# A change to a kernel

A Trainium2 kernel in Tile for eight cores. Each change is traced through the code before it is run; then its result is given, and at the end why.

## The inputs

From the reference program:

~~~python
kernel_name = 'mk_decoder_postln_d1_seqx_r8_6158b8'
~~~

The reference program's inputs, by name, type and shape, before any split over the cores:

~~~text
x: bfloat16 [32, 64, 128]
ctx_1024: bfloat16 [32, 64, 128]
L0_attn_in_proj_w: bfloat16 [384, 128]
L0_attn_in_proj_b: bfloat16 [384]
L0_attn_out_proj_w: bfloat16 [128, 128]
L0_attn_out_proj_b: bfloat16 [128]
L0_xattn_Wq: bfloat16 [128, 128]
L0_xattn_bq: bfloat16 [128]
L0_xattn_Wk: bfloat16 [128, 128]
L0_xattn_bk: bfloat16 [128]
L0_xattn_Wv: bfloat16 [128, 128]
L0_xattn_bv: bfloat16 [128]
L0_xattn_Wo: bfloat16 [128, 128]
L0_xattn_bo: bfloat16 [128]
L0_ffn_sW1: bfloat16 [1, 128, 512]
L0_ffn_sb1: bfloat16 [1, 512]
L0_ffn_sW2: bfloat16 [1, 512, 128]
L0_ffn_sb2: bfloat16 [1, 128]
L0_ffn_rW1: bfloat16 [15, 128, 256]
L0_ffn_rb1: bfloat16 [15, 256]
L0_ffn_rW2: bfloat16 [15, 256, 128]
L0_ffn_rb2: bfloat16 [15, 128]
L0_ffn_gW: bfloat16 [128, 15]
L0_ffn_gb: bfloat16 [15]
~~~

## The kernel

This version passes the check below.

~~~python
from concourse import mybir
import numpy as np
import ml_dtypes
AF = mybir.ActivationFunctionType
ALU = mybir.AluOpType
AX = mybir.AxisListType
BF = mybir.dt.bfloat16
F32 = mybir.dt.float32
EPS = 1e-5
def input_shard_spec():
    ax = ("core_a", "core_b", "hbm")
    return {"x": (None, ax, None), "ctx_1024": (ax, None, None)}
def _consts():
    p = np.arange(128)
    ident = np.eye(128)
    maskq = ((p[:, None] % 32) // 8 == np.arange(4)[None, :]).astype(np.float64)
    sel = np.zeros((128, 8, 32))
    for g in range(4):
        for b in range(8):
            sel[32 * g + b, b, :] = -1.0
    res = np.eye(128)
    res[0:127, 127] = -1.0
    res[127, :] = 0.0
    parts = [ident, maskq, -ident, sel.reshape(128, 256), res, 2.0 * res]
    return np.concatenate(parts, axis=1).astype(ml_dtypes.bfloat16)
def kernel(tc, ins, outs):
    with tc.manual_schedule():
        _body(tc, ins, outs)
def _body(tc, ins, outs):
    nc = tc.nc
    out = outs[0]
    V, A, G, SP = nc.vector, nc.scalar, nc.gpsimd, nc.sync
    def mm(o, l, r, start=True, stop=True, tp=None):
        return nc.tensor.matmul(o, lhsT=l, rhs=r, start=start, stop=stop, skip_group_check=True, tile_position=tp)
    T = nc.tensor.transpose
    cd = nc.inline_tensor(_consts(), name="kconsts")
    with tc.sbuf_pool(name="sb", bufs=1) as pool, tc.psum_pool(name="ps", bufs=1) as pp:
        def sb(name, shape, dt=BF):
            return pool.tile(shape, dt, name=name)
        def ps(name, shape, bank, dt=F32):
            return pp.tile(shape, dt, name=name, offset=2048 * bank)
        xs = sb("xs", [128, 2, 128])
        xv = ins["x"].rearrange("s (t b) e -> t b s e", t=2)
        ct = sb("ct", [128, 516])
        ws = sb("ws", [128, 3, 128])
        inb = sb("inb", [1, 384])
        cs = sb("cs", [128, 2, 128])
        wos = sb("wos", [128, 128])
        wx = sb("wx", [128, 2, 128])
        NW = 512 + 3840
        W = sb("W", [128, NW + 144])
        Wb = sb("Wb", [128, NW + 144])
        bxt = sb("bxt", [16, 4, 32])
        bv = sb("bv", [1, 128])
        wop = sb("wop", [128, 2, 8, 128])
        vxb = sb("vxb", [128, 2, 16, 2, 32])
        res = sb("res", [128, 2, 128])
        ob = sb("ob", [1, 128])
        rb2 = sb("rb2", [15, 128])
        w2s = sb("w2s", [128, 4, 128])
        w2r = sb("w2r", [128, 15, 2, 128])
        SP.dma_start(out=ws[:], in_=ins["L0_attn_in_proj_w"].rearrange("(k p) i -> p k i", p=128))
        A.dma_start(out=ct[:, 0:132], in_=cd[:, 0:132])
        A.dma_start(out=xs[:, 0, :], in_=xv[0])
        SP.dma_start(out=xs[:, 1, :], in_=xv[1])
        A.preload_act_table_set("natural_log_exp_and_others")
        SP.dma_start(out=inb[:], in_=ins["L0_attn_in_proj_b"][:].unsqueeze(0))
        SP.dma_start(out=ct[:, 132:516], in_=cd[:, 132:516])
        SP.dma_start(out=wos[:], in_=ins["L0_attn_out_proj_w"][:, :])
        SP.dma_start(out=cs[:], in_=ins["ctx_1024"].rearrange("n t e -> (n t) e").rearrange("(t p) e -> p t e", p=128))
        for i, k in enumerate(("k", "v")):
            SP.dma_start(out=wx[:, i, :], in_=ins["L0_xattn_W" + k][:, :])
        SP.dma_start(out=W[0:127, NW + 16:NW + 144], in_=ins["L0_xattn_Wq"][0:127, :])
        SP.dma_start(out=Wb[0:127, NW + 16:NW + 144], in_=ins["L0_xattn_Wq"][127:128, :].to_broadcast([127, 128]))
        SP.dma_start(out=W[0:127, 0:512], in_=ins["L0_ffn_sW1"][0, 0:127, :])
        SP.dma_start(out=Wb[0:127, 0:512], in_=ins["L0_ffn_sW1"][0, 127:128, :].to_broadcast([127, 512]))
        for e0, e1 in ((0, 7), (7, 15)):
            c = slice(512 + 256 * e0, 512 + 256 * e1)
            n = e1 - e0
            SP.dma_start(out=W[0:127, c].rearrange("d (e f) -> d e f", e=n),
                         in_=ins["L0_ffn_rW1"][e0:e1, 0:127, :].rearrange("e d f -> d e f"))
            SP.dma_start(out=Wb[0:127, c].rearrange("d (e f) -> d e f", e=n),
                         in_=ins["L0_ffn_rW1"][e0:e1, 127:128, :].rearrange("e d f -> d e f").to_broadcast([127, n, 256]))
        SP.dma_start(out=w2s[:], in_=ins["L0_ffn_sW2"][0].rearrange("(p k) d -> p k d", k=4))
        SP.dma_start(out=w2r[:], in_=ins["L0_ffn_rW2"].rearrange("e (p j) d -> p e j d", j=2))
        ones = sb("ones", [1, 256])
        V.memset(ones[:], 1.0)
        epst = sb("epst", [128, 1], F32)
        V.memset(epst[:], EPS)
        mhalf = sb("mhalf", [128, 1], F32)
        V.memset(mhalf[:], -0.5)
        nm = sb("nm", [128, 4, 32])
        V.memset(nm[:], 0.0)
        vX = sb("vX", [128, 2, 4, 4, 4, 9])
        V.memset(vX[:].rearrange("p a q h b c -> p (a q h b c)"), 0.0)
        for b4 in range(4):
            V.memset(vX[32 * b4:32 * b4 + 32, :, :, :, b4, 8:9].rearrange("p a q h c -> p (a q h) c"), 1.0)
        x1n = sb("x1n", [128, 2, 128])
        V.memset(x1n[:, :, 127:128], 1.0)
        x2n = [sb(f"x2n{p}", [128, 128]) for p in range(2)]
        for p in range(2):
            V.memset(x2n[p][:, 127:128], 1.0)
        V.memset(bxt[:], 0.0)
        wqp = sb("wqp", [128, 16, 32])
        G.memset(wqp[:], 0.0)
        V.memset(wop[:], 0.0)
        V.memset(vxb[:], 0.0)
        G.dma_start(out=ob[:], in_=ins["L0_attn_out_proj_b"][:].unsqueeze(0))
        G.dma_start(out=W[127:128, NW + 16:NW + 144], in_=ins["L0_xattn_bq"][:].unsqueeze(0))
        G.dma_start(out=Wb[127:128, NW + 16:NW + 144], in_=cd[127:128, 516:644])
        G.dma_start(out=bv[:], in_=ins["L0_xattn_bv"][:].unsqueeze(0))
        G.dma_start(out=bxt[:, :, 0:8], in_=ins["L0_xattn_bk"].rearrange("(c d) -> c d", d=8).unsqueeze(1).to_broadcast([16, 4, 8]))
        G.dma_start(out=res[0:127], in_=cd[0:127, 516:772].rearrange("p (a c) -> p a c", a=2))
        G.dma_start(out=res[127:128, 0, :], in_=ins["L0_xattn_bo"][:].unsqueeze(0))
        G.dma_start(out=res[127:128, 1, :], in_=ins["L0_ffn_sb2"][:, :])
        wo2 = ins["L0_xattn_Wo"].rearrange("(g c d) e -> g d c e", g=2, c=8)
        for g in range(2):
            for n2 in range(2):
                r = 64 * g + 32 * n2
                G.dma_start(out=wop[r:r + 8, n2, :, :], in_=wo2[g])
        G.dma_start(out=W[0:127, NW:NW + 15], in_=ins["L0_ffn_gW"][0:127, :])
        G.dma_start(out=Wb[0:127, NW:NW + 15], in_=ins["L0_ffn_gW"][127:128, :].to_broadcast([127, 15]))
        G.dma_start(out=W[127:128, NW:NW + 15], in_=ins["L0_ffn_gb"][:].unsqueeze(0))
        G.dma_start(out=W[127:128, 0:512], in_=ins["L0_ffn_sb1"][:, :])
        G.dma_start(out=W[127:128, 512:NW], in_=ins["L0_ffn_rb1"].rearrange("e f -> (e f)").unsqueeze(0))
        G.dma_start(out=rb2[:], in_=ins["L0_ffn_rb2"][:, :])
        def fold(a, b):
            V.tensor_tensor(W[0:127, a:b], W[0:127, a:b], Wb[0:127, a:b], ALU.subtract)
        ident = ct[:, 0:128]
        maskq = ct[:, 128:132]
        negi = ct[:, 132:260]
        sel = ct[:, 260:516]
        maskf = sb("maskf", [128, 4], F32)
        V.tensor_copy(maskf[:], maskq)
        xT = sb("xT", [128, 256])
        for t in range(2):
            pxT = ps(f"pxT{t}", [128, 128], 4 if t == 0 else 2, BF)
            T(pxT[:], xs[:, t, :], ident)
            V.tensor_copy(xT[:, 128 * t:128 * t + 128], pxT[:])
        pwT = ps("pwT", [128, 2, 128], 5, BF)
        pwV = ps("pwV", [128, 128], 3, BF)
        for k in range(2):
            T(pwT[:, k, :], ws[:, k, :], ident)
        T(pwV[:], ws[:, 2, :], ident)
        wT = sb("wT", [128, 3, 128])
        A.copy(wT[:, 0:2], pwT[:])
        V.tensor_copy(wT[:, 2], pwV[:])
        pQ = [ps(f"pQ{k}", [128, 256], 6 - k) for k in range(2)]
        pK = ps("pK", [128, 256], 7)
        pV = ps("pV", [128, 2, 128], 4)
        for t_, c in ((pQ[0], 0), (pQ[1], 0), (pK, 1)):
            mm(t_[:], inb[:, 128 * c:128 * c + 128], ones[:, 0:256], stop=False)
        for t_, c in ((pQ[0], 0), (pQ[1], 0), (pK, 1)):
            mm(t_[:], wT[:, c, :], xT[:], start=False)
        for bh in range(2):
            mm(pV[:, bh, :], ones[:, 0:128], inb[:, 256:384], start=(bh == 0), stop=False)
        for bh in range(2):
            mm(pV[:, bh, :], xT[:, 128 * bh:128 * bh + 128], wT[:, 2, :], start=False)
        kT = sb("kT", [128, 8, 32])
        qbd = sb("qbd", [128, 8, 4, 32])
        pQv = [t_[:].rearrange("p (b s) -> p b s", b=8) for t_ in pQ]
        qv = V.tensor_tensor(qbd[:, :, 0:2].rearrange("p b h s -> p h b s"),
                             pQv[0].unsqueeze(1).to_broadcast([128, 2, 8, 32]),
                             maskq[:, 0:2].unsqueeze(2).unsqueeze(3).to_broadcast([128, 2, 8, 32]), ALU.mult)
        for h in (2, 3):
            qa = A.activation(qbd[:, :, h], pQv[1], AF.Copy, scale=maskf[:, h:h + 1])
            tc.declare_no_dep(qa.ins, qv.ins, reason="disjoint heads")
        V.tensor_copy(kT[:].rearrange("p b s -> p (b s)"), pK[:])
        for b4 in range(4):
            r = slice(32 * b4, 32 * b4 + 32)
            A.copy(vX[r, :, :, :, b4, 0:8].rearrange("p a q h d -> p (a q h) d"), pV[r].rearrange("p a (g d) -> p (a g) d", d=8))
        pcT = ps("pcT", [128, 256], 3, BF)
        for t in range(2):
            T(pcT[:, 128 * t:128 * t + 128], cs[:, t, :], ident)
        cT = sb("cT", [128, 256])
        V.tensor_copy(cT[:], pcT[:])
        wop_perm = sb("wosp", [128, 4, 4, 8])
        V.tensor_copy(wop_perm[:], wos[:].rearrange("o (hq h d) -> o h hq d", hq=4, h=4))
        S1a = ps("S1a", [128, 4, 512], 0)
        for hq in range(4):
            r = slice(32 * hq, 32 * hq + 32)
            for b in range(8):
                mm(S1a[:, hq, 32 * b:32 * b + 32], qbd[r, b].rearrange("p h s -> p (h s)"), kT[r, b, :], tp=(32 * hq, 0))
        poW = ps("poW", [128, 128], 5, BF)
        T(poW[:], wop_perm[:].rearrange("o h q d -> o (h q d)"), ident)
        owT = sb("owT", [128, 128])
        A.copy(owT[:], poW[:])
        pVr = ps("pVr", [128, 2, 128], 6)
        for p in range(2):
            mm(pVr[:, p, :], cT[:, 128 * p:128 * p + 128], wx[:, 1, :], start=(p == 0), stop=False)
            mm(pVr[:, p, :], ones[:, 0:128], bv[:], start=False)
        vr = sb("vr", [128, 2, 128])
        A.copy(vr[:], pVr[:])
        vd = nc.dram_tensor("vscratch", [256, 128], BF)
        SP.dma_start(out=vd[:, :].rearrange("(p t) e -> t p e", p=2), in_=vr[:])
        vd4 = vd[:, :].rearrange("(p n h r) (c d) -> p n r c h d", p=2, n=2, h=16, c=16)
        for n2 in range(2):
            for p in range(2):
                for r4 in range(4):
                    SP.dma_start(out=vxb[64 * n2 + r4:64 * n2 + 64:4, p, :, n2, 0:8], in_=vd4[p, n2, r4])
        for a in range(2):
            V.tensor_reduce(nm[:, 2 * a:2 * a + 2, 0:8],
                            S1a[:, 2 * a:2 * a + 2, 0:256].rearrange("p q (b k) -> p q b k", k=32), AX.X, ALU.max)
        pnT = ps("pnT", [128, 128], 7, BF)
        T(pnT[:], nm[:].rearrange("p q b -> p (q b)"), ident)
        nmT = sb("nmT", [128, 128])
        V.tensor_copy(nmT[:], pnT[:])
        S1b = S1a[:, :, 256:512]
        for hq in range(4):
            r = slice(32 * hq, 32 * hq + 32)
            for bh in range(2):
                for b4 in range(4):
                    b = 4 * bh + b4
                    mm(S1b[32 * b4:32 * b4 + 32, hq, 128 * bh:128 * bh + 128], kT[r, b, :],
                       qbd[r, b].rearrange("p h s -> p (h s)"), start=(bh == 0), stop=False, tp=(32 * hq, 32 * b4))
        pT = sb("pT", [128, 4, 256])
        for hq in range(4):
            r = slice(32 * hq, 32 * hq + 32)
            for bh in range(2):
                mm(S1b[:, hq, 128 * bh:128 * bh + 128], sel[r, 128 * bh:128 * bh + 128], nmT[r, :],
                   start=False, tp=(32 * hq, 0))
        for a in range(2):
            A.activation(pT[:, 2 * a:2 * a + 2, :], S1a[:, 2 * a:2 * a + 2, 256:512], AF.Exp, scale=8.0 ** -0.5)
        V.tensor_tensor(wqp[:, :, 0:8], W[:, NW + 16:NW + 144].rearrange("e (c d) -> e c d", d=8),
                        Wb[:, NW + 16:NW + 144].rearrange("e (c d) -> e c d", d=8), ALU.subtract)
        fold(0, 2304)
        A1 = ps("A1", [128, 2, 4, 4, 9], 6)
        for hq in range(4):
            for bh in range(2):
                for h in range(4):
                    mm(A1[32 * h:32 * h + 32, bh, hq], pT[:, hq, 128 * bh + 32 * h:128 * bh + 32 * h + 32],
                       vX[:, bh, hq, h], tp=(0, 32 * h))
        pY = [ps(f"pY{t}", [128, 128], 4 + t) for t in range(2)]
        for t in range(2):
            mm(pY[t][:], xT[:, 128 * t:128 * t + 128], ident, stop=False)
            mm(pY[t][:], ones[:, 0:128], ob[:], start=False, stop=False)
        rc = sb("rc", [128, 2, 4, 4], F32)
        V.reciprocal(rc[:], A1[:, :, :, :, 8])
        om = sb("om", [128, 2, 4, 4, 8])
        oT = sb("oT", [128, 2, 128])
        for t in range(2):
            V.tensor_tensor(om[:, t].rearrange("p b q d -> p q b d"), A1[:, t, :, :, 0:8],
                            rc[:, t].unsqueeze(3).to_broadcast([128, 4, 4, 8]), ALU.mult)
            V.transpose(oT[:, t, :], om[:, t].rearrange("p b q d -> p (b q d)"))
            mm(pY[t][:], oT[:, t, :], owT[:], start=False)
        def heads8(pt, wsrc, src, m=8):
            for c in range(16):
                for j in range(4):
                    mm(pt[32 * j:32 * j + m, c, :], wsrc[:, m * c:m * c + m], src(j),
                       start=(m == 32 and c % 8 == 0), tp=(0, 32 * j))
        cTv = cT[:].rearrange("e (n hh j r) -> e n hh j r", n=4, hh=4, j=4)
        csrc = lambda j: cTv[:, :, :, j, :].rearrange("e n hh r -> e (n hh) r")
        pKx = ps("pKx", [128, 16, 64], 2)
        for k in range(2):
            mm(pKx[:, 8 * k:8 * k + 8, :], bxt[:].rearrange("c j d -> c (j d)"),
               ct[0:16, 8 * k:8 * k + 8].unsqueeze(2).to_broadcast([16, 8, 64]), stop=False)
        st = sb("l1s", [128, 2, 6], F32)
        mv = sb("l1m", [128, 2, 2], F32)
        rs = sb("l1r", [128, 2], F32)
        for t in range(2):
            V.bn_stats(st[:, t, :], pY[t][:])
            V.bn_aggr(mv[:, t, :], st[:, t, :])
            A.activation(rs[:, t:t + 1], mv[:, t, 1:2], AF.Ln, bias=epst[:])
            A.activation(rs[:, t:t + 1], rs[:, t:t + 1], AF.Exp, scale=-0.5)
        x1s = sb("x1s", [128, 256])
        x1sv = x1s[:].rearrange("e (s b) -> e b s", b=8)
        px1 = [ps(f"px1{t}", [128, 128], 7 * t, BF) for t in range(2)]
        for t in range(2):
            V.tensor_scalar(x1n[:, t, 0:127], pY[t][:, 0:127], mv[:, t, 0:1], rs[:, t:t + 1], ALU.subtract, ALU.mult)
            T(px1[t][:], x1n[:, t, :], ident)
            cp = A.copy if t == 0 else V.tensor_copy
            cp(x1sv[:, 4 * t:4 * t + 4, :], px1[t][:].rearrange("e (b s) -> e b s", b=4))
        x1r = sb("x1r", [128, 8, 32])
        with tc.collective(replica_groups=[list(range(8))], shared_outs=[x1r[:]], sems=1) as cc:
            cc.remote_dma_broadcast_einops(x1r[:], x1s[:], remote_sem=cc.sems[0], rearrange="R p (S c) -> S p R c")
            cc.wait_inc(cc.sems[0], 16, acquire=[x1r[:]])
        heads8(pKx, wx[:, 0], csrc)
        def pm(t):
            return t.rearrange("p c (g r) -> p c g r", r=4)
        kx = sb("kx", [128, 16, 16, 4])
        qx = sb("qx", [128, 16, 16, 4])
        A.copy(kx[:].rearrange("p g c r -> p c g r"), pm(pKx[:]))
        fold(2304, NW + 15)
        x1tok = sb("x1tok", [128, 4, 8, 8])
        G.tensor_copy(x1tok[:], x1r[:].rearrange("e R (n b) -> e n R b", n=4))
        x1v = x1r[:].rearrange("e (hh jl) (n jh r) -> e hh jl n jh r", jl=2, n=4, jh=2)
        pQx = ps("pQx", [128, 16, 64], 4)
        heads8(pQx, wqp[:].rearrange("e c d -> e (c d)"),
               lambda j: x1v[:, :, j // 2, :, j % 2, :].rearrange("e hh n r -> e n hh r"), m=32)
        qd = qx[:].rearrange("p g c r -> p c g r")
        A.copy(qd[:, :, 0:8], pm(pQx[:])[:, :, 0:8])
        V.tensor_copy(qd[:, :, 8:16], pm(pQx[:])[:, :, 8:16])
        kxv = kx[:].rearrange("p (n hh) c r -> p n hh (c r)", n=4)
        qxv = qx[:].rearrange("p (n hh) c r -> p n hh (c r)", n=4)
        S2 = [ps(f"S2{p}", [128, 4, 512], 4 * p) for p in range(2)]
        S2v = [S2[p][:, :, 0:256].rearrange("p j (h t) -> p j h t", h=4) for p in range(2)]
        E = [sb(f"E{p}", [128, 4, 4, 64]) for p in range(2)]
        En = [sb(f"En{p}", [128, 4, 4, 64]) for p in range(2)]
        mx = sb("mx", [128, 2, 64])
        lnd = sb("lnd", [128, 2, 64], F32)
        rcx = sb("rcx", [128, 2, 64])
        for p in range(2):
            for n2 in range(2):
                n = 2 * p + n2
                for hh in range(4):
                    for j in range(4):
                        r = slice(32 * j, 32 * j + 8)
                        mm(S2v[p][64 * n2:64 * n2 + 64, j, hh, :], kxv[r, n, hh], qxv[r, n, hh],
                           start=(hh == 0), stop=False, tp=(32 * j, 64 * n2))
        for p in range(2):
            V.tensor_reduce(mx[:, p, :], S2v[p].rearrange("p j h t -> p t j h"), AX.XY, ALU.max)
            for j in range(4):
                mm(S2v[p][:, j], negi, mx[:, p, :].unsqueeze(1).to_broadcast([128, 4, 64]), start=False)
            A.activation(E[p][:].rearrange("p j h t -> p j (h t)"), S2[p][:, :, 0:256], AF.Exp, scale=128.0 ** -0.5)
        for p in range(2):
            pD = ps(f"pD{p}", [128, 64], 4 * p)
            for i in range(16):
                mm(pD[:], ident, E[p][:, i // 4, i % 4, :], start=(i == 0), stop=(i == 15))
            A.activation(lnd[:, p, :], pD[:], AF.Ln)
            A.activation(rcx[:, p, :], lnd[:, p, :], AF.Exp, scale=-1.0)
            V.tensor_tensor(En[p][:], E[p][:], rcx[:, p, :].unsqueeze(1).unsqueeze(1).to_broadcast([128, 4, 4, 64]), ALU.mult)
        A.preload_act_table_set("gelu_and_others")
        obx = sb("obx", [128, 2, 8, 16, 4])
        A2 = [[ps(f"A2{p}{k}", [128, 8, 32], 4 * p + 1 + k) for k in range(2)] for p in range(2)]
        py = [ps(f"py{p}", [128, 128], 4 * p + 3) for p in range(2)]
        for p in range(2):
            for h in range(16):
                for g in range(2):
                    mm(A2[p][h // 8][64 * g:64 * g + 64, h % 8, :], vxb[:, p, h].rearrange("q n d -> q (n d)"),
                       En[p][:, h % 4, h // 4, 32 * g:32 * g + 32], tp=(0, 64 * g))
            mm(py[p][:], x1tok[:, 2 * p:2 * p + 2].rearrange("e n R b -> e (n R b)"), res[:, 0, :], stop=False)
            for k, eng in ((0, A.copy), (1, V.tensor_copy)):
                eng(obx[:, p, :, 8 * k:8 * k + 8].rearrange("q c h r -> q h c r"),
                    A2[p][k][:].rearrange("q h (c r) -> q h c r", c=8))
        mvs = {}
        def ln_stats(name, y, act=False):
            s_ = sb(name + "s", [128, 6], F32)
            m_ = sb(name + "m", [128, 2], F32)
            r_ = sb(name + "r", [128, 1], F32)
            V.bn_stats(s_[:], y)
            V.bn_aggr(m_[:], s_[:])
            if act:
                A.activation(r_[:], m_[:, 1:2], AF.Ln, bias=epst[:])
                A.activation(r_[:], r_[:], AF.Exp, scale=-0.5)
                mvs[name] = (m_, r_)
                return
            G.tensor_scalar(r_[:], m_[:, 1:2], EPS, None, ALU.add)
            G.tensor_tensor(r_[:], r_[:], mhalf[:], ALU.pow)
            mvs[name] = (m_, r_)
        def ln_apply(name, dst, y):
            m_, r_ = mvs[name]
            V.tensor_scalar(dst, y, m_[:, 0:1], r_[:], ALU.subtract, ALU.mult)
        for p in range(2):
            for c in range(8):
                for n2 in range(2):
                    mm(py[p][64 * n2:64 * n2 + 64, :], obx[:, p, c].rearrange("q h r -> q (h r)"), wop[:, n2, c, :],
                       start=False, tp=(0, 64 * n2))
            ln_stats(f"l2{p}", py[p][:])
        x2T = [sb(f"x2T{p}", [128, 128]) for p in range(2)]
        def x2_finish(p):
            ln_apply(f"l2{p}", x2n[p][:, 0:127], py[p][:, 0:127])
            px2 = ps(f"px2{p}", [128, 128], 4 * p, BF)
            T(px2[:], x2n[p][:], ident)
            V.tensor_copy(x2T[p][:], px2[:])
        gate = [sb(f"gate{p}", [128, 16], F32) for p in range(2)]
        gT = [sb(f"gT{p}", [15, 128]) for p in range(2)]
        def router(p):
            pl = ps(f"pl{p}", [128, 16], 6 if p == 0 else 4)
            mm(pl[:, 0:15], x2T[p][:], W[:, NW:NW + 15])
            m8 = sb(f"m8{p}", [128, 8], F32)
            V.max(m8[:], pl[:, 0:15])
            nm8 = sb(f"nm8{p}", [128, 1], F32)
            V.tensor_scalar(nm8[:], m8[:, 0:1], -0.5, None, ALU.mult)
            msk = sb(f"msk{p}", [128, 15], F32)
            V.tensor_scalar(msk[:], pl[:, 0:15], m8[:, 2:3], None, ALU.is_ge)
            th = sb(f"th{p}", [128, 15], F32)
            A.activation(th[:], pl[:, 0:15], AF.Tanh, bias=nm8[:], scale=0.5)
            den = sb(f"den{p}", [128, 15], F32)
            V.tensor_scalar(den[:], th[:], -1.0, 1.0, ALU.mult, ALU.add)
            V.reciprocal(den[:], den[:])
            ex = sb(f"ex{p}", [128, 15], F32)
            V.scalar_tensor_tensor(ex[:], th[:], 1.0, den[:], ALU.add, ALU.mult)
            sm = sb(f"sm{p}", [128, 1], F32)
            V.tensor_reduce(sm[:], ex[:], AX.X, ALU.add)
            V.reciprocal(sm[:], sm[:])
            V.scalar_tensor_tensor(gate[p][:, 0:15], ex[:], sm[:], msk[:], ALU.mult, ALU.mult)
            gbf = sb(f"gbf{p}", [128, 15])
            V.tensor_copy(gbf[:], gate[p][:, 0:15])
            return gbf
        def gate_T(p, gbf):
            pg = ps(f"pg{p}", [128, 128], 4, BF)
            T(pg[0:15, :], gbf[:], ident)
            V.tensor_copy(gT[p][:], pg[0:15, :])
        w1sv = W[:, 0:512].rearrange("d (p k) -> d k p", k=4)
        w1rv = W[:, 512:NW].rearrange("d (e p j) -> d e j p", e=15, j=2)
        groups = [[("s", k) for k in range(4)] + [("r", e, j) for e in (0, 1) for j in (0, 1)]]
        for e0 in (2, 6, 10, 14):
            groups.append([("r", e, j) for e in range(e0, min(e0 + 4, 15)) for j in (0, 1)])
        NG = len(groups)
        steps = [(p, g) for p in range(2) for g in range(NG)]
        hbs, ygs = {}, {}
        F = [None, None]
        def up(i):
            p, g = steps[i]
            grp = groups[g]
            H = ps(f"H{i}", [128, 8, 128], 2 * (i % 2))
            for k, ch in enumerate(grp):
                w = w1sv[:, ch[1], :] if ch[0] == "s" else w1rv[:, ch[1], ch[2], :]
                mm(H[:, k, :], w, x2T[p][:], start=(k % 4 == 0))
            hb = sb(f"hb{i}", [128, 8, 128])
            A.activation(hb[:, 0:len(grp), :], H[:, 0:len(grp), :], AF.Gelu)
            if i == len(steps) - 1:
                A.preload_act_table_set("natural_log_exp_and_others")
            hbs[i] = hb
        def down(i):
            p, g = steps[i]
            grp, hb = groups[g], hbs[i]
            exps = [(ch[1], k) for k, ch in enumerate(grp) if ch[0] == "r" and ch[2] == 0]
            ne = len(exps)
            Y = ps(f"Y{i}", [128, 4, 128], 6 + i % 2)
            for q, (e, k) in enumerate(exps):
                mm(Y[:, q, :], hb[:, k, :], w2r[:, e, 0, :], start=(q == 0), stop=False)
                mm(Y[:, q, :], hb[:, k + 1, :], w2r[:, e, 1, :], start=False)
            if g == 0:
                F[p] = ps(f"F{p}", [128, 128], 5 - p)
                mm(F[p][:], x2T[p][:], res[:, 1, :], start=True, stop=False)
                for k in range(4):
                    mm(F[p][:], hb[:, k, :], w2s[:, k, :], start=False, stop=False)
            yg = sb(f"yg{i}", [128, 4, 128])
            e0 = exps[0][0]
            V.tensor_tensor(yg[:, 0:ne, :], Y[:, 0:ne, :],
                            gate[p][:, e0:e0 + ne].unsqueeze(2).to_broadcast([128, ne, 128]), ALU.mult)
            ygs[i] = (yg, ne)
        def acc(i):
            p, g = steps[i]
            yg, ne = ygs[i]
            for q in range(ne):
                mm(F[p][:], ident, yg[:, q, :], start=False)
            if g == 1:
                mm(F[p][:], gT[p][:], rb2[:], start=False)
        every = [sb(f"every{p}", [64, 8, 256]) for p in range(2)]
        ov = out.rearrange("(R p n) (u two) e -> p (n u) R (two e)", R=8, p=2, two=2)
        def finish(p):
            ln_stats(f"l3{p}", F[p][:], act=(p == 1))
            yo = sb(f"yo{p}", [128, 128])
            ln_apply(f"l3{p}", yo[:], F[p][:])
            with tc.collective(replica_groups=[list(range(8))], shared_outs=[every[p][:]], sems=1) as cc:
                cc.remote_dma_broadcast_einops(every[p][:], yo[:], remote_sem=cc.sems[0], repeat="R (p two) f -> S p R (two f)",
                                               sizes={"two": 2})
                cc.wait_inc(cc.sems[0], 16, acquire=[every[p][:]])
                SP.dma_start(out=ov[p], in_=every[p][:])
        gb_ = [None, None]
        x2_finish(0)
        gb_[0] = router(0)
        up(0)
        up(1)
        x2_finish(1)
        for i in range(2, len(steps) + 2):
            if i == 2:
                gate_T(0, gb_[0])
            if i == 4:
                gb_[1] = router(1)
            if i == 5:
                gate_T(1, gb_[1])
            if i < len(steps):
                up(i)
            if 0 <= i - 1 < len(steps) and i >= 2:
                if i == 2:
                    down(0)
                down(i - 1)
            if 0 <= i - 2 < len(steps):
                acc(i - 2)
                if steps[i - 2][1] == NG - 1:
                    finish(steps[i - 2][0])
~~~

## The check

Each version is built for the chip and then run in the instruction-level simulator with its race detector on. The run must end, and the outputs must be finite and agree with the reference within bounds. A version can fail by a data race, a semaphore race, a deadlock, NaN or inf, wrong values, a read of memory that it has not written, or a refusal by the build. The simulator fills memory that was never written with NaN and refuses most reads of bytes that still belong to an earlier tile. Tile gives a tile its slot at its first write; tiles of one tag take their slots in the order in which the code first writes them, while other ready work may be reordered; a deadlock over slots is found when the kernel is built.

## Change 1, to the kernel above

~~~diff
--- before.py
+++ after.py
@@ -39,10 +39,11 @@
             return pool.tile(shape, dt, name=name)
         def ps(name, shape, bank, dt=F32):
             return pp.tile(shape, dt, name=name, offset=2048 * bank)
-        xs = sb("xs", [128, 2, 128])
+        xs = [sb(f"xs{t}", [128, 128]) for t in range(2)]
         xv = ins["x"].rearrange("s (t b) e -> t b s e", t=2)
         ct = sb("ct", [128, 516])
-        ws = sb("ws", [128, 3, 128])
+        ws = sb("ws", [128, 2, 128])
+        wv = sb("wv", [128, 128])
         inb = sb("inb", [1, 384])
         cs = sb("cs", [128, 2, 128])
         wos = sb("wos", [128, 128])
@@ -59,30 +60,31 @@
         rb2 = sb("rb2", [15, 128])
         w2s = sb("w2s", [128, 4, 128])
         w2r = sb("w2r", [128, 15, 2, 128])
-        SP.dma_start(out=ws[:], in_=ins["L0_attn_in_proj_w"].rearrange("(k p) i -> p k i", p=128))
+        wsv = ins["L0_attn_in_proj_w"].rearrange("(k p) i -> p k i", p=128)
+        SP.dma_start(out=ws[:, 0:2], in_=wsv[:, 0:2])
         A.dma_start(out=ct[:, 0:132], in_=cd[:, 0:132])
-        A.dma_start(out=xs[:, 0, :], in_=xv[0])
-        SP.dma_start(out=xs[:, 1, :], in_=xv[1])
+        SP.dma_start(out=xs[0][:], in_=xv[0])
+        A.dma_start(out=xs[1][:], in_=xv[1])
         A.preload_act_table_set("natural_log_exp_and_others")
         SP.dma_start(out=inb[:], in_=ins["L0_attn_in_proj_b"][:].unsqueeze(0))
+        SP.dma_start(out=wv[:], in_=wsv[:, 2])
+        SP.dma_start(out=cs[:], in_=ins["ctx_1024"].rearrange("n t e -> (n t) e").rearrange("(t p) e -> p t e", p=128))
+        SP.dma_start(out=wos[:], in_=ins["L0_attn_out_proj_w"][:, :])
         SP.dma_start(out=ct[:, 132:516], in_=cd[:, 132:516])
-        SP.dma_start(out=wos[:], in_=ins["L0_attn_out_proj_w"][:, :])
-        SP.dma_start(out=cs[:], in_=ins["ctx_1024"].rearrange("n t e -> (n t) e").rearrange("(t p) e -> p t e", p=128))
-        for i, k in enumerate(("k", "v")):
+        for i, k in ((1, "v"), (0, "k")):
             SP.dma_start(out=wx[:, i, :], in_=ins["L0_xattn_W" + k][:, :])
         SP.dma_start(out=W[0:127, NW + 16:NW + 144], in_=ins["L0_xattn_Wq"][0:127, :])
         SP.dma_start(out=Wb[0:127, NW + 16:NW + 144], in_=ins["L0_xattn_Wq"][127:128, :].to_broadcast([127, 128]))
         SP.dma_start(out=W[0:127, 0:512], in_=ins["L0_ffn_sW1"][0, 0:127, :])
         SP.dma_start(out=Wb[0:127, 0:512], in_=ins["L0_ffn_sW1"][0, 127:128, :].to_broadcast([127, 512]))
-        for e0, e1 in ((0, 7), (7, 15)):
+        def load_w1(e0, e1):
             c = slice(512 + 256 * e0, 512 + 256 * e1)
             n = e1 - e0
             SP.dma_start(out=W[0:127, c].rearrange("d (e f) -> d e f", e=n),
                          in_=ins["L0_ffn_rW1"][e0:e1, 0:127, :].rearrange("e d f -> d e f"))
             SP.dma_start(out=Wb[0:127, c].rearrange("d (e f) -> d e f", e=n),
                          in_=ins["L0_ffn_rW1"][e0:e1, 127:128, :].rearrange("e d f -> d e f").to_broadcast([127, n, 256]))
-        SP.dma_start(out=w2s[:], in_=ins["L0_ffn_sW2"][0].rearrange("(p k) d -> p k d", k=4))
-        SP.dma_start(out=w2r[:], in_=ins["L0_ffn_rW2"].rearrange("e (p j) d -> p e j d", j=2))
+        load_w1(0, 7)
         ones = sb("ones", [1, 256])
         V.memset(ones[:], 1.0)
         epst = sb("epst", [128, 1], F32)
@@ -92,9 +94,7 @@
         nm = sb("nm", [128, 4, 32])
         V.memset(nm[:], 0.0)
         vX = sb("vX", [128, 2, 4, 4, 4, 9])
-        V.memset(vX[:].rearrange("p a q h b c -> p (a q h b c)"), 0.0)
-        for b4 in range(4):
-            V.memset(vX[32 * b4:32 * b4 + 32, :, :, :, b4, 8:9].rearrange("p a q h c -> p (a q h) c"), 1.0)
+        G.memset(vX[:].rearrange("p a q h b c -> p (a q h b c)"), 0.0)
         x1n = sb("x1n", [128, 2, 128])
         V.memset(x1n[:, :, 127:128], 1.0)
         x2n = [sb(f"x2n{p}", [128, 128]) for p in range(2)]
@@ -103,7 +103,9 @@
         V.memset(bxt[:], 0.0)
         wqp = sb("wqp", [128, 16, 32])
         G.memset(wqp[:], 0.0)
-        V.memset(wop[:], 0.0)
+        for b4 in range(4):
+            G.memset(vX[32 * b4:32 * b4 + 32, :, :, :, b4, 8:9].rearrange("p a q h c -> p (a q h) c"), 1.0)
+        G.memset(wop[:], 0.0)
         V.memset(vxb[:], 0.0)
         G.dma_start(out=ob[:], in_=ins["L0_attn_out_proj_b"][:].unsqueeze(0))
         G.dma_start(out=W[127:128, NW + 16:NW + 144], in_=ins["L0_xattn_bq"][:].unsqueeze(0))
@@ -130,32 +132,28 @@
         maskq = ct[:, 128:132]
         negi = ct[:, 132:260]
         sel = ct[:, 260:516]
+        xT = sb("xT", [128, 256])
+        for t in range(2):
+            pxT = ps(f"pxT{t}", [128, 128], 4 if t == 0 else 2, BF)
+            T(pxT[:], xs[t][:], ident)
+            V.tensor_copy(xT[:, 128 * t:128 * t + 128], pxT[:])
+            if t == 0:
+                pwT = ps("pwT", [128, 2, 128], 5, BF)
+                for k in range(2):
+                    T(pwT[:, k, :], ws[:, k, :], ident)
         maskf = sb("maskf", [128, 4], F32)
         V.tensor_copy(maskf[:], maskq)
-        xT = sb("xT", [128, 256])
-        for t in range(2):
-            pxT = ps(f"pxT{t}", [128, 128], 4 if t == 0 else 2, BF)
-            T(pxT[:], xs[:, t, :], ident)
-            V.tensor_copy(xT[:, 128 * t:128 * t + 128], pxT[:])
-        pwT = ps("pwT", [128, 2, 128], 5, BF)
         pwV = ps("pwV", [128, 128], 3, BF)
-        for k in range(2):
-            T(pwT[:, k, :], ws[:, k, :], ident)
-        T(pwV[:], ws[:, 2, :], ident)
         wT = sb("wT", [128, 3, 128])
         A.copy(wT[:, 0:2], pwT[:])
-        V.tensor_copy(wT[:, 2], pwV[:])
         pQ = [ps(f"pQ{k}", [128, 256], 6 - k) for k in range(2)]
         pK = ps("pK", [128, 256], 7)
         pV = ps("pV", [128, 2, 128], 4)
+        for k in range(2):
+            mm(pQ[k][:], inb[:, 0:128], ones[:], stop=False)
         for t_, c in ((pQ[0], 0), (pQ[1], 0), (pK, 1)):
-            mm(t_[:], inb[:, 128 * c:128 * c + 128], ones[:, 0:256], stop=False)
-        for t_, c in ((pQ[0], 0), (pQ[1], 0), (pK, 1)):
-            mm(t_[:], wT[:, c, :], xT[:], start=False)
-        for bh in range(2):
-            mm(pV[:, bh, :], ones[:, 0:128], inb[:, 256:384], start=(bh == 0), stop=False)
-        for bh in range(2):
-            mm(pV[:, bh, :], xT[:, 128 * bh:128 * bh + 128], wT[:, 2, :], start=False)
+            mm(t_[:], wT[:, c, :], xT[:], start=(c == 1))
+        T(pwV[:], wv[:], ident)
         kT = sb("kT", [128, 8, 32])
         qbd = sb("qbd", [128, 8, 4, 32])
         pQv = [t_[:].rearrange("p (b s) -> p b s", b=8) for t_ in pQ]
@@ -166,6 +164,11 @@
             qa = A.activation(qbd[:, :, h], pQv[1], AF.Copy, scale=maskf[:, h:h + 1])
             tc.declare_no_dep(qa.ins, qv.ins, reason="disjoint heads")
         V.tensor_copy(kT[:].rearrange("p b s -> p (b s)"), pK[:])
+        V.tensor_copy(wT[:, 2], pwV[:])
+        for bh in range(2):
+            mm(pV[:, bh, :], ones[:, 0:128], inb[:, 256:384], start=(bh == 0), stop=False)
+        for bh in range(2):
+            mm(pV[:, bh, :], xT[:, 128 * bh:128 * bh + 128], wT[:, 2, :], start=False)
         for b4 in range(4):
             r = slice(32 * b4, 32 * b4 + 32)
             A.copy(vX[r, :, :, :, b4, 0:8].rearrange("p a q h d -> p (a q h) d"), pV[r].rearrange("p a (g d) -> p (a g) d", d=8))
@@ -194,10 +197,13 @@
         vd = nc.dram_tensor("vscratch", [256, 128], BF)
         SP.dma_start(out=vd[:, :].rearrange("(p t) e -> t p e", p=2), in_=vr[:])
         vd4 = vd[:, :].rearrange("(p n h r) (c d) -> p n r c h d", p=2, n=2, h=16, c=16)
+        load_w1(7, 15)
         for n2 in range(2):
             for p in range(2):
                 for r4 in range(4):
-                    SP.dma_start(out=vxb[64 * n2 + r4:64 * n2 + 64:4, p, :, n2, 0:8], in_=vd4[p, n2, r4])
+                    (SP if p else A).dma_start(out=vxb[64 * n2 + r4:64 * n2 + 64:4, p, :, n2, 0:8], in_=vd4[p, n2, r4])
+        SP.dma_start(out=w2s[:], in_=ins["L0_ffn_sW2"][0].rearrange("(p k) d -> p k d", k=4))
+        SP.dma_start(out=w2r[:], in_=ins["L0_ffn_rW2"].rearrange("e (p j) d -> p e j d", j=2))
         for a in range(2):
             V.tensor_reduce(nm[:, 2 * a:2 * a + 2, 0:8],
                             S1a[:, 2 * a:2 * a + 2, 0:256].rearrange("p q (b k) -> p q b k", k=32), AX.X, ALU.max)
@@ -241,6 +247,7 @@
         for t in range(2):
             V.tensor_tensor(om[:, t].rearrange("p b q d -> p q b d"), A1[:, t, :, :, 0:8],
                             rc[:, t].unsqueeze(3).to_broadcast([128, 4, 4, 8]), ALU.mult)
+        for t in range(2):
             V.transpose(oT[:, t, :], om[:, t].rearrange("p b q d -> p (b q d)"))
             mm(pY[t][:], oT[:, t, :], owT[:], start=False)
         def heads8(pt, wsrc, src, m=8):
@@ -289,7 +296,7 @@
                lambda j: x1v[:, :, j // 2, :, j % 2, :].rearrange("e hh n r -> e n hh r"), m=32)
         qd = qx[:].rearrange("p g c r -> p c g r")
         A.copy(qd[:, :, 0:8], pm(pQx[:])[:, :, 0:8])
-        V.tensor_copy(qd[:, :, 8:16], pm(pQx[:])[:, :, 8:16])
+        A.copy(qd[:, :, 8:16], pm(pQx[:])[:, :, 8:16])
         kxv = kx[:].rearrange("p (n hh) c r -> p n hh (c r)", n=4)
         qxv = qx[:].rearrange("p (n hh) c r -> p n hh (c r)", n=4)
         S2 = [ps(f"S2{p}", [128, 4, 512], 4 * p) for p in range(2)]
@@ -319,7 +326,6 @@
             A.activation(lnd[:, p, :], pD[:], AF.Ln)
             A.activation(rcx[:, p, :], lnd[:, p, :], AF.Exp, scale=-1.0)
             V.tensor_tensor(En[p][:], E[p][:], rcx[:, p, :].unsqueeze(1).unsqueeze(1).to_broadcast([128, 4, 4, 64]), ALU.mult)
-        A.preload_act_table_set("gelu_and_others")
         obx = sb("obx", [128, 2, 8, 16, 4])
         A2 = [[ps(f"A2{p}{k}", [128, 8, 32], 4 * p + 1 + k) for k in range(2)] for p in range(2)]
         py = [ps(f"py{p}", [128, 128], 4 * p + 3) for p in range(2)]
@@ -355,10 +361,10 @@
                 for n2 in range(2):
                     mm(py[p][64 * n2:64 * n2 + 64, :], obx[:, p, c].rearrange("q h r -> q (h r)"), wop[:, n2, c, :],
                        start=False, tp=(0, 64 * n2))
-            ln_stats(f"l2{p}", py[p][:])
+            ln_stats(f"l2{p}", py[p][:], act=True)
+        A.preload_act_table_set("gelu_and_others")
         x2T = [sb(f"x2T{p}", [128, 128]) for p in range(2)]
         def x2_finish(p):
-            ln_apply(f"l2{p}", x2n[p][:, 0:127], py[p][:, 0:127])
             px2 = ps(f"px2{p}", [128, 128], 4 * p, BF)
             T(px2[:], x2n[p][:], ident)
             V.tensor_copy(x2T[p][:], px2[:])
@@ -375,6 +381,8 @@
             V.tensor_scalar(msk[:], pl[:, 0:15], m8[:, 2:3], None, ALU.is_ge)
             th = sb(f"th{p}", [128, 15], F32)
             A.activation(th[:], pl[:, 0:15], AF.Tanh, bias=nm8[:], scale=0.5)
+            return th, msk
+        def router2(p, th, msk):
             den = sb(f"den{p}", [128, 15], F32)
             V.tensor_scalar(den[:], th[:], -1.0, 1.0, ALU.mult, ALU.add)
             V.reciprocal(den[:], den[:])
@@ -394,8 +402,8 @@
         w1sv = W[:, 0:512].rearrange("d (p k) -> d k p", k=4)
         w1rv = W[:, 512:NW].rearrange("d (e p j) -> d e j p", e=15, j=2)
         groups = [[("s", k) for k in range(4)] + [("r", e, j) for e in (0, 1) for j in (0, 1)]]
-        for e0 in (2, 6, 10, 14):
-            groups.append([("r", e, j) for e in range(e0, min(e0 + 4, 15)) for j in (0, 1)])
+        for e0, e1 in ((2, 6), (6, 10), (10, 13), (13, 15)):
+            groups.append([("r", e, j) for e in range(e0, e1) for j in (0, 1)])
         NG = len(groups)
         steps = [(p, g) for p in range(2) for g in range(NG)]
         hbs, ygs = {}, {}
@@ -430,6 +438,10 @@
             e0 = exps[0][0]
             V.tensor_tensor(yg[:, 0:ne, :], Y[:, 0:ne, :],
                             gate[p][:, e0:e0 + ne].unsqueeze(2).to_broadcast([128, ne, 128]), ALU.mult)
+            if ne >= 2:
+                h = ne // 2
+                V.tensor_tensor(yg[:, 0:h, :], yg[:, 0:h, :], yg[:, ne - h:ne, :], ALU.add)
+                ne = ne - h
             ygs[i] = (yg, ne)
         def acc(i):
             p, g = steps[i]
@@ -449,26 +461,29 @@
                                                sizes={"two": 2})
                 cc.wait_inc(cc.sems[0], 16, acquire=[every[p][:]])
                 SP.dma_start(out=ov[p], in_=every[p][:])
-        gb_ = [None, None]
-        x2_finish(0)
-        gb_[0] = router(0)
+        NS = len(steps)
+        for p in range(2):
+            ln_apply(f"l2{p}", x2n[p][:, 0:127], py[p][:, 0:127])
+            if p == 0:
+                x2_finish(0)
+        r0 = router(0)
         up(0)
+        x2_finish(1)
+        g0 = router2(0, *r0)
         up(1)
-        x2_finish(1)
-        for i in range(2, len(steps) + 2):
-            if i == 2:
-                gate_T(0, gb_[0])
+        up(2)
+        gate_T(0, g0)
+        for i in range(2, NS + 3):
             if i == 4:
-                gb_[1] = router(1)
+                r1 = router(1)
+                g1 = router2(1, *r1)
             if i == 5:
-                gate_T(1, gb_[1])
-            if i < len(steps):
+                gate_T(1, g1)
+            if 2 < i < NS:
                 up(i)
-            if 0 <= i - 1 < len(steps) and i >= 2:
-                if i == 2:
-                    down(0)
-                down(i - 1)
-            if 0 <= i - 2 < len(steps):
-                acc(i - 2)
-                if steps[i - 2][1] == NG - 1:
-                    finish(steps[i - 2][0])
+            if i - 2 < NS:
+                down(i - 2)
+            if 0 <= i - 3:
+                acc(i - 3)
+                if steps[i - 3][1] == NG - 1:
+                    finish(steps[i - 3][0])
~~~

### Trace

1. Diff inventory, in order.
   - `xs` becomes two [128,128] tiles; `ws` shrinks to [128,2,128]; new `wv` [128,128].
   - Loads reorder: `ws[:, 0:2]`, `xs[0]` on SP, `xs[1]` on A, `wv`, then `cs`, `wos`, `ct[:, 132:516]`, `wx` v before k.
   - `load_w1` replaces the loop; range (7,15) and `w2s`/`w2r` move after `vr`.
   - `vX` and `wop` memsets move from V to G.
   - Front end: `pwT` (bank 5) between `pxT0` (4) and `pxT1` (2); `pwV` (3) and `pV` (4) move later; `pK` loses its bias matmul.
   - `vxb` loads with p=0 go to A.
   - `om` loop splits; second `qd` copy goes to A.
   - Layernorm 2 uses Ln/Exp on A; the gelu preload moves after it.
   - Router splits; expert groups become (2,6),(6,10),(10,13),(13,15); `yg` is folded pairwise; the final loop is rescheduled.

2. Input tiles. `wsv[:, 0:2]` is [128,2,128] into `ws[:, 0:2]`, and `wsv[:, 2]` is [128,128] into `wv[:]`. Readers are `T(pwT[:, k, :], ws[:, k, :], ident)` for k=0,1, and `T(pwV[:], wv[:], ident)`. `xs[t][:]` has the [128,128] shape that the old slice had. No reader of the old `ws[:, 2, :]` remains. Byte totals are unchanged.

3. Front-end banks. `pQ[1]` takes bank 5 from `pwT`; is `pwT` read first? `A.copy(wT[:, 0:2], pwT[:])` stands before the first `mm(pQ[k][:], ...)`, so the tile dependency points backward. `pV` takes bank 4 from `pxT0`, already copied to `xT`. `pcT` takes bank 3 from `pwV`; `V.tensor_copy(wT[:, 2], pwV[:])` stands before it and before the `pV` matmul reading `wT[:, 2, :]`. `S1a` covers banks 0-3 after `pcT` has gone to `cT`.

4. Accumulation flags. `pQ` bias matmuls use the default start=True and stop=False; the second uses `start=(c == 1)`, False for c=0, so it adds. `pK` has c=1: start=True, single write, and no stale bits are added. `pV` still opens with bh=0 only; the Trainium skill's PSUM page says this clears the whole bank, so bh=1's columns are overwritten once and then added.

5. Does losing the key bias change the answer? A score gains q·bk, the same for each key of one query and head. `nm` is the maximum over keys from `S1a`, and `S1b` uses the same `kT`, so both shift equally and softmax cancels it. The query bias, which does matter, is kept by `inb[:, 0:128]`. Values keep theirs via `inb[:, 256:384]`. The outcome is algebraically equal.

6. Memsets on G. The zero fill of `vX` precedes the four one-fills in G's program; both touch partition blocks aligned to 32, so each Q7 core rewrites only its own 16 partitions. The A copies write columns 0:8 later, with Tile carrying the cross-engine wait. `wop` is zeroed before its G DMAs at `wop[r:r + 8, ...]`. All are SBUF, legal for G.

7. DRAM scratch. `vd` is written by an SP DMA and now read on A for p=0: is the read ordered? The queue was never a valid ordering; the Trainium skill's DMA page says a DMA reading another's output needs its completion semaphore even on the same queue. The former eight-per-half SP reads therefore already depended on a tracked edge over `vd`, and that edge also covers an A issuer. The builder's tracking of `nc.dram_tensor` is not printed, so this is the residual risk. No cycle arises: `vr` comes from an earlier A copy, then SP writes, then A reads. `vxb` targets are disjoint partitions or p planes, after `V.memset(vxb[:], 0.0)`.

8. Late weights. `load_w1(7, 15)` fills columns 2304:4352; `fold(0, 2304)` does not read them and `fold(2304, NW + 15)` is emitted later. `w2s` and `w2r` are first read in `down`. Each writer precedes its reader.

9. Layernorm 2 and tables. Both `ln_stats(..., act=True)` calls run Ln and Exp before `A.preload_act_table_set("gelu_and_others")`; only Tanh and Gelu follow on A until the last `up` restores the Ln/Exp set. `finish(0)` uses G's pow, `finish(1)` runs after `up(9)`. `ln_apply` has left `x2_finish` and is called for both p before `x2_finish(1)`, so `x2n[1]` is written.

10. Tail banks before the loop. `px20` uses bank 0 after `pD0`; `pl0` bank 6 after `A2[1][1]` was copied; `H0` banks 0-1 after `px20`; `px21` bank 4 after `pD1`; `H1` banks 2-3, where `py0` in bank 3 was last read by `ln_apply("l20")`; `H2` banks 0-1 after the gelu of `H0`; `pg0` bank 4 after the `x2T[1]` copy. No earlier tile is accessed after its successor starts.

11. Loop, NG=5, NS=10.
    - i=2: `down(0)` writes `Y0` in bank 6 and opens `F0` in bank 5; `gate[0]` came from `router2(0, *r0)`.
    - i=3: `up(3)` banks 2-3, `down(1)` bank 7 (py1 already read), `acc(0)` after `F0` opened.
    - i=4: `pl1` bank 4; `acc(1)` uses `gT[0]`, written by the earlier `gate_T`.
    - i=5: `pg1` bank 4, `up(5)`, `down(3)`, `acc(2)`.
    - i=7: `down(5)` opens `F1` in bank 4 after `pg1`; `acc(4)` and `finish(0)` use bank 5.
    - i=11: `down(9)`. i=12: `acc(9)`, `finish(1)`. Every step gets one up, down and acc.

12. Groups. The sizes are 8, 8, 8, 6, 4 chunks, covering experts 0-14 once; `start=(k % 4 == 0)` opens each H bank at k=0 and 4. With ne=4, h=2: 0,1 gain 2,3. With ne=3, h=1: slot 0 gains 2, slot 1 stays, and two are summed. With ne=2, slot 0 gains 1. The add is an in-place SBUF bf16 `tensor_tensor` with identical input and output positions; it costs one more rounding.

13. Remaining moves. The `om` split keeps both writes before their transposes. `A.copy(qd[:, :, 8:16], ...)` reads PSUM legally on A. `router` reads `pl` completely before returning `th, msk`, and `router2` returns `gbf` for `gate_T`.

14. Weighing. No certain fault was found. The riskiest access is A's read of `vd`, closed by the completion dependency that the SP reads of the same scratch also require. Smaller risks are the extra bf16 rounding and slightly different statistics moving a near-tied top-3 choice. The forecast is a pass.

Verdict before the run: it passes the check (chance of passing: 84 in 100).

### Result

The version passed the check.

## Why change 1 passed

A near version read memory that it had not written, or went out of bounds:

~~~text
concourse.bass_interp.WorkerFailure: Worker process crashed during simulation: 1 (exit code 1), 2 (exit code 1), 3 (exit code 1), 4 (exit code 1), 5 (exit code 1), 6 (exit code 1), 7 (exit code 1), 8 (exit code 1)
Worker 1 raised RuntimeError: Attempt to read data for sbuf tensor wT_196 (id: 37) accessed memory that's uninitialized
(The other workers' errors are in this exception's `raised`, and on stderr.)
~~~

From that version to this one:

~~~diff
--- before.py
+++ after.py
@@ -155,8 +155,4 @@
             mm(t_[:], wT[:, c, :], xT[:], start=(c == 1))
         T(pwV[:], wv[:], ident)
-        for bh in range(2):
-            mm(pV[:, bh, :], ones[:, 0:128], inb[:, 256:384], start=(bh == 0), stop=False)
-        for bh in range(2):
-            mm(pV[:, bh, :], xT[:, 128 * bh:128 * bh + 128], wT[:, 2, :], start=False)
         kT = sb("kT", [128, 8, 32])
         qbd = sb("qbd", [128, 8, 4, 32])
@@ -170,4 +166,8 @@
         V.tensor_copy(kT[:].rearrange("p b s -> p (b s)"), pK[:])
         V.tensor_copy(wT[:, 2], pwV[:])
+        for bh in range(2):
+            mm(pV[:, bh, :], ones[:, 0:128], inb[:, 256:384], start=(bh == 0), stop=False)
+        for bh in range(2):
+            mm(pV[:, bh, :], xT[:, 128 * bh:128 * bh + 128], wT[:, 2, :], start=False)
         for b4 in range(4):
             r = slice(32 * b4, 32 * b4 + 32)
~~~

The easiest place to break was `wT[:, 2]`. The change moves the value-weight transpose `T(pwV[:], wv[:], ident)` behind the query and key matmuls and its evacuation behind the `kT` copy, so the reader had to move as well. In this version `V.tensor_copy(wT[:, 2], pwV[:])` stands before `mm(pV[:, bh, :], xT[:, 128 * bh:128 * bh + 128], wT[:, 2, :], start=False)`.

The rule comes from the code and the message: under `manual_schedule` a dependency runs from an earlier traced access to a later one, so a read traced before its only write has nothing to wait for. The near version has the four `pV` matmuls directly after `T(pwV[:], ...)`, ahead of that copy. `A.copy(wT[:, 0:2], pwT[:])` fills only slots 0 and 1, so slot 2 is unwritten; the message names `wT_196` as uninitialized on worker 1 and lists all eight workers as crashed.

Bank 4 also stays in order: `pxT0` is copied to `xT` before `pV` opens. The dropped key bias adds q·bk to every key of a query alike, so softmax removes it up to rounding.

The trace in hindsight. Step 3 decided it: it places the `wT[:, 2]` copy before the `pV` matmul, exactly what the near version lacks. Step 14 ranked the `vd` read first instead.

Step 6 is false: "each Q7 core rewrites only its own 16 partitions". Cores count from the operand's start partition, so the one-fill at `32 * b4` runs on cores 0 and 1, while the zero fill of those rows ran on cores 2·b4 and 2·b4+1. For b4 = 1, 2, 3 different cores write the same bytes, and G's program order does not order them. Whether a wait stands between them is not printed; on the chip this is not run.

Step 7 rested on unprinted tracking of `vscratch`; the simulator pass settles that, and the bf16 rounding within the check's bounds.

To carry over. When a PSUM evacuation is moved later in a hand-scheduled kernel, check that every reader of that exact slice is still traced after it. When overlapping memsets move to Pool, count the cores from each operand's start partition.
